# A change to a kernel

A Trainium2 kernel in raw Bass. Each change is traced through the code before it is run; then its result is given, and at the end why.

## The inputs

From the reference program:

~~~python
kernel_name = 'mk_flamingo_gated_d1_seqx_r8_f29c62'
~~~

The reference program's inputs, by name, type and shape:

~~~text
x: float32 [16, 128, 128]
ctx_1024: float32 [16, 77, 128]
g_xattn: float32 [1]
g_ffn: float32 [1]
L0_xattn_Wq: float32 [128, 128]
L0_xattn_Wkv: float32 [128, 256]
L0_xattn_Wproj: float32 [128, 128]
L0_xattn_q_gamma: float32 [8]
L0_xattn_k_gamma: float32 [8]
L0_ffn_Wg: float32 [128, 8]
L0_ffn_bg: float32 [8]
L0_ffn_W1: float32 [8, 128, 512]
L0_ffn_b1: float32 [8, 512]
L0_ffn_W3: float32 [8, 128, 512]
L0_ffn_b3: float32 [8, 512]
L0_ffn_W2: float32 [8, 512, 128]
L0_ffn_b2: float32 [8, 128]
~~~

## The kernel

This version passes the check below. Parts that the changes do not touch are left out, as marked.

~~~python
import concourse.bass as bass
from concourse import mybir
from concourse.alu_op_type import AluOpType as ALU
from contextlib import ExitStack
P = 128
NBATCH = 16
D = 128
HEADS = 16
HD = D // HEADS
KEYS = 77
FF = 512
EXPERTS = 8
CB = 4
CHUNKS = NBATCH // CB
CT = CB * P
FB = FF // P
UNITS = EXPERTS * FB
HG = 4
GROUPS = HEADS // HG
SLOT = 32
VW = HD + 1
VG = 8
VS = VG * VW
# ... lines 24 to 57 stand in the diff
def first_phase():
    return Phase(0, None, 0, ALONE)
# ... lines 60 to 63 left out
def build(nc, x, ctx_in, gx, gf, Wq, Wkv, Wproj, qg, kg, Wg, bg, W1, b1, W3, b3, W2, b2, consts, out):
    f32, f32r = mybir.dt.float32, mybir.dt.float32r
    i32, u32 = mybir.dt.int32, mybir.dt.uint32
    ACT, AX = mybir.ActivationFunctionType, mybir.AxisListType
    with ExitStack() as stack:
        def sb(name, shape, dt=f32):
            return stack.enter_context(nc.sbuf_tensor(name, shape, dt))
# ... lines 71 to 75 left out
        hmask = cst[:, P:P + HG]
# ... lines 77 to 80 left out
        sel = sb("sel", [SLOT, EXPERTS], f32r)
        acc = sb("acc", [P, CT])
# ... lines 83 to 87 left out
        wg = sb("wg", [D, 2, EXPERTS], f32r)
        EW = 3 * FF
        w_hi = sb("w_hi", [P, EXPERTS, EW], f32r)
        w_lo = sb("w_lo", [P, EXPERTS, EW], f32r)
        b1_sb, b3_sb = sb("b1_sb", [P, UNITS]), sb("b3_sb", [P, UNITS])
        bg_sb = sb("bg_sb", [P, EXPERTS])
        WR = 3 * EXPERTS
        b2_raw, b2_d = sb("b2_raw", [WR, D]), sb("b2_d", [WR, D])
        b2_hi, b2_s = sb("b2_hi", [WR, D], f32r), sb("b2_s", [WR, D], f32r)
# ... lines 97 to 102 left out
        pad, one = sb("pad", [P, 1]), sb("one", [P, 1])
        stats = sb("stats", [P, CB, 6])
# ... lines 105 to 111 stand in the diff
        NR = CB * HEADS
        ss = sb("ss", [P, 2 * NR])
        nt1, nt2, rinv = sb("nt1", [P, 2 * NR]), sb("nt2", [P, 2 * NR]), sb("rinv", [P, 2 * NR])
        qn, qhi = sb("qn", [P, CT]), sq.bitcast(f32r)
        kn, khi = sb("kn", [KEYS, CT]), on[0:KEYS, :, :].rearrange("p b d -> p (b d)").bitcast(f32r)
        q_st = sb("q_st", [P, CB, HEADS, SLOT])
        k_st = q_st[0:KEYS]
        qTh = sb("qTh", [D, CT], f32r)
# ... lines 120 to 125 stand in the diff
        oa = sb("oa", [VS, 2 * P])
        rden = sb("rden", [P, HEADS])
        oh, ol = xh, xl
        x2h, x2l = sb("x2h", [D, CT], f32r), sb("x2l", [D, CT], f32r)
        lg, ex, pr = sb("lg", [P, CB, EXPERTS]), sb("ex", [P, CB, EXPERTS]), sb("pr", [P, CB, EXPERTS])
        r4, s4 = sb("r4", [P, CB]), sb("s4", [P, CB])
        top = sb("top", [P, CB, 8])
# ... lines 133 to 136 left out
        c_st = sb("c_st", [P, CB, SLOT])
        cT = sb("cT", [SLOT, CT], f32r)
# ... lines 139 to 147 stand in the diff
        y = bank("y")
        score = [bank("score0"), bank("score1")]
        mix = bank("mix")
# ... lines 151 to 155 left out
        w_hi_done, w_lo_done = sem("w_hi_done"), sem("w_lo_done")
        init_done, tanh_done, b2_hi_done = sem("init_done"), sem("tanh_done"), sem("b2_hi_done")
        gk_done = sem("gk_done")
        link_s = sem("link_s")
        mix_full, mix_free = sem("mix_full"), sem("mix_free")
# ... lines 161 to 164 left out
        qn_done, kn_done, qhi_done, khi_done = sem("qn_done"), sem("kn_done"), sem("qhi_done"), sem("khi_done")
        qdup_done, kdup_done, klo_done = sem("qdup_done"), sem("kdup_done"), sem("klo_done")
        kbd_done, va_done = sem("kbd_done"), sem("va_done")
        pv_half = sem("pv_half")
        shift_done, on_done, oh_done, x1_done = sem("shift_done"), sem("on_done"), sem("oh_done"), sem("x1_done")
        xn2_done, x2h_done = sem("xn2_done"), sem("x2h_done")
        lg_done, ex_done, cst_done = sem("lg_done"), sem("ex_done"), sem("cst_done")
        up_full, gt_full = sem("up_full"), sem("gt_full")
        sil_done, h_done, hh_done, hl_done = sem("sil_done"), sem("h_done"), sem("hh_done"), sem("hl_done")
        y_part, y_free, acc_done, f_full = sem("y_part"), sem("y_free"), sem("acc_done"), sem("f_full")
        block = stack.enter_context(nc.Block())
        def mix_at(ph, name):
            return ph.base + (ph.order.index(name) + 1)
        def mix_before(ph, name):
            return ph.base + ph.order.index(name)
        def score_at(c, kind, b, g):
            return len(SCORE) * c + SCORE[(kind, b, g)] + 1
        def score_bank(kind, b, g):
# ... lines 183 to 188 stand in the diff
        def _(sp):
            sp.dma_start(cst[:, :], consts).then_inc(cst_in, 16)
            sp.dma_start(wq_raw[:, :], Wq).then_inc(small_in, 16)
            sp.dma_start(wkv_raw[:, :], Wkv).then_inc(small_in, 16)
# ... lines 193 to 213 left out
            def load(c):
# ... lines 215 to 221 stand in the diff
                sp.sem_inc(outb_free, 1)
# ... lines 223 to 230 left out
        def _(pool):
            def same(dst, src):
                ones = one[0:src.shape[0], :]
                while len(ones.shape) < len(src.shape):
                    ones = ones.unsqueeze(1)
                return nc.gpsimd.tensor_tensor(dst, src, ones.to_broadcast(list(src.shape)), ALU.mult)
            def split(e):
                pool.wait_ge(w_hi_done, e + 1)
                nc.gpsimd.tensor_tensor(w_lo[:, e, :], w_raw[:, e % 2, :], w_hi[:, e, :].bitcast(f32),
# ... lines 240 to 306 stand in the diff
            act.wait_ge(small_in, 64)
            nc.scalar.copy(wq[:, 0, :], wq_raw[:, :]).then_inc(small_hi, 1)
            nc.scalar.copy(wkv[:, 0, :], wkv_raw[:, :]).then_inc(small_hi, 1)
# ... lines 310 to 315 left out
            nc.scalar.copy(b2_hi[:, :], b2_raw[:, :]).then_inc(b2_hi_done, 1)
            def split(e):
                act.wait_ge(w_in[e % 2], 48 * (e // 2 + 1))
# ... lines 319 to 326 stand in the diff
                        k = score_bank("sc", b, j)
                        act.wait_ge(score_full, score_at(c, "sc", b, j))
                        if b >= 1 and j == 0:
                            act.wait_ge(pv_half, CB * c + b)
                        if b >= 1 and j == 2:
# ... lines 332 to 341 stand in the diff
                    nc.scalar.copy(xh[:, :], mix[:, :]).then_inc(xh_done, 1)
                elif n == "q":
                    nc.scalar.activation(sq[:, :], mix[:, :], ACT.Square).then_inc(qsq_done, 1)
# ... lines 345 to 360 left out
                elif n[:2] == "qS":
                    b = int(n[2:])
                    nc.scalar.copy(qsT[:, b % 2, :, :].rearrange("p i t -> p (i t)"),
                                   mix[:, :]).then_inc(mix_free, 1)
                elif n[:2] == "pv":
# ... lines 366 to 422 stand in the diff
            ve.memset(q_st[:, :, :, :], 0.0).then_inc(init_done, 1)
            ve.memset(c_st[:, :, :], 0.0).then_inc(init_done, 1)
            ve.memset(va[:, :, :, :], 0.0).then_inc(init_done, 1)
            dve.wait_ge(init_done, 3)
            for g in range(2):
# ... lines 428 to 433 stand in the diff
            dve.wait_ge(init_done, 4)
            ve.scalar_tensor_tensor(out=gk[:, :], in0=gk[:, :], scalar=float(HD) ** -0.5, in1=gq[:, :],
                                    op0=ALU.mult, op1=ALU.mult).then_inc(gk_done, 1)
# ... lines 437 to 443 left out
            for k, (raw, hi, lo) in enumerate([(wq_raw[:, :], wq[:, 0, :], wq[:, 1, :]),
# ... lines 445 to 448 left out
                ve.tensor_tensor(lo, raw, hi.bitcast(f32), ALU.subtract).then_inc(small_lo, 1)
            links = [0]
            def link(c, ins):
# ... lines 452 to 466 stand in the diff
                link(c, ve.tensor_scalar(t1.bitcast(i32), v.bitcast(i32), 1, None, ALU.logical_shift_right))
                link(c, ve.tensor_scalar(dst.bitcast(i32), t1.bitcast(i32), -1.0, float(MAGIC), ALU.mult, ALU.add))
# ... lines 469 to 491 left out
            def heads(ap):
                return ap.rearrange("p (h d) -> p h d", d=HD)
            ROOTS = (ss[:, :], rinv[:, :], nt1[:, :], nt2[:, :])
            def attn(ph, n):
# ... lines 496 to 505 left out
                elif n == "xT":
                    dve.wait_ge(xh_done, c + 1)
# ... lines 508 to 514 stand in the diff
                                     ALU.subtract).then_inc(mix_free, 1)
                elif n == "kv1":
# ... lines 517 to 523 stand in the diff
                elif n == "rs1":
                    newton(c, *ROOTS, steps=2)
                elif n == "kn":
                    dve.wait_ge(mix_free, mix_at(ph, "kv1"))
                    rk = rinv[0:KEYS, NR:2 * NR]
                    for b in range(CB):
                        ins = ve.tensor_tensor(heads(kn[:, b * D:(b + 1) * D]), heads(kvr[:, b, 0:D]),
                                               rk[:, b * HEADS:(b + 1) * HEADS].unsqueeze(2)
                                               .to_broadcast([KEYS, HEADS, HD]), ALU.mult)
# ... lines 533 to 535 left out
                elif n == "qn":
                    ve.tensor_tensor(heads(qn[:, :]), heads(qr[:, :]),
                                     rinv[:, 0:NR].unsqueeze(2).to_broadcast([P, NR, HD]), ALU.mult).then_inc(qn_done, 1)
                    dve.wait_ge(kn_done, c + 1)
# ... lines 540 to 561 stand in the diff
                        ve.tensor_reduce(q_st[:, b, HG * g:HG * (g + 1), 3 * HD], src, AX.X, ALU.max,
# ... lines 563 to 578 left out
                elif n == "proj":
                    dve.wait_ge(mix_full, mix_at(ph, "proj"))
                    dve.wait_ge(tanh_done, 1)
                    ve.scalar_tensor_tensor(out=x1_chunk(c), in0=mix[:, :], scalar=gates[:, 0:1],
                                            in1=xc[:, :, :].rearrange("p b d -> p (b d)"),
# ... lines 584 to 596 stand in the diff
                                 ALU.add).then_inc(mix_free, 1)
                dve.wait_ge(mix_free, mix_at(ph, "gate"))
# ... lines 599 to 604 stand in the diff
                link(c, ve.tensor_tensor(pr[:, :, :], ex[:, :, :],
                                         r4[:, :].unsqueeze(2).to_broadcast([P, CB, EXPERTS]), ALU.mult))
                hold()
                for b in range(CB):
                    ins = ve.max(top[:, b, :], pr[:, b, :])
                link(c, ins)
                hold()
                for b in range(CB):
# ... lines 613 to 618 stand in the diff
                link(c, ve.tensor_tensor(top[:, :, 0:2], top[:, :, 0:2],
                                         r4[:, :].unsqueeze(2).to_broadcast([P, CB, 2]), ALU.mult))
                io = iota.unsqueeze(1).to_broadcast([P, CB, EXPERTS])
                for k, e in enumerate((e1, e2)):
                    link(c, ve.tensor_tensor(e[:, :, :], io, topf[:, :, k:k + 1].to_broadcast([P, CB, EXPERTS]),
                                             ALU.is_equal))
                    link(c, ve.tensor_tensor(e[:, :, :], e[:, :, :],
                                             top[:, :, k:k + 1].to_broadcast([P, CB, EXPERTS]), ALU.mult))
                link(c, ve.tensor_tensor(e1[:, :, :], e1[:, :, :], e2[:, :, :], ALU.add))
                link(c, ve.tensor_copy(chi[:, :, :], e1[:, :, :]))
                ve.tensor_copy(c_st[:, :, 0:EXPERTS], chi[:, :, :].bitcast(f32))
                ve.tensor_copy(c_st[:, :, 2 * EXPERTS:3 * EXPERTS], chi[:, :, :].bitcast(f32))
                ve.tensor_tensor(c_st[:, :, EXPERTS:2 * EXPERTS], e1[:, :, :], chi[:, :, :].bitcast(f32),
                                 ALU.subtract).then_inc(cst_done, 1)
            def weigh_y(ph, e):
                c = ph.ffn
                dve.wait_ge(y_part, UNITS * c + FB * (e + 1))
                dve.wait_ge(mix_free, mix_at(ph, f"w{e}"))
                if e == 0:
                    dve.wait_ge(outb_free, c + 1)
# ... lines 639 to 654 stand in the diff
                dve.wait_ge(f_full, c + 1)
# ... lines 656 to 678 stand in the diff
            pe.wait_ge(cst_in, 16)
            pe.wait_ge(small_hi, 5)
            pe.wait_ge(small_lo, 4)
            def three(dst, a_hi, a_lo, b_hi, b_lo, start=True, stop=True):
                nc.tensor.matmul(dst, a_hi, b_hi, start=start, stop=False)
                nc.tensor.matmul(dst, a_lo, b_hi, start=False, stop=False)
                return nc.tensor.matmul(dst, a_hi, b_lo, start=False, stop=stop)
            def turn(dst, src, n):
# ... lines 687 to 698 stand in the diff
                        k = score_bank(kind, b, g)
                        pe.wait_ge(score_free[k], score_before(c, kind, b, g))
# ... lines 701 to 728 left out
                elif n[:2] == "pv":
                    b = int(n[2:])
# ... lines 731 to 736 stand in the diff
                        last = turn(mix[:, b * P:(b + 1) * P], xn[:, b, :], P)
# ... lines 738 to 776 left out
                elif n[:2] == "oT":
                    for g in range(2):
                        last = turn(mix[:, g * VS:(g + 1) * VS], oa[:, g * P:(g + 1) * P], VS)
                elif n == "proj":
# ... lines 781 to 857 stand in the diff
    import concourse.bacc as bacc
# ... lines 859 to 861 left out
    sel = np.zeros((P, EXPERTS), np.float32)
    for e in range(EXPERTS):
        sel[e, e] = 1
        sel[e + EXPERTS, e] = 1
    consts = np.concatenate([
        np.eye(P, dtype=np.float32),
        (np.arange(P)[:, None] // HD % HG == np.arange(HG)[None, :]).astype(np.float32),
        np.tile(np.arange(EXPERTS, dtype=np.float32), (P, 1)),
        (np.arange(P)[:, None] < 2 * EXPERTS).astype(np.float32),
        (np.arange(P)[:, None] >= 2 * EXPERTS).astype(np.float32),
        sel], axis=1)
# ... lines 873 to 887 left out
~~~

## The check

Each version is built for the chip and then run in the instruction-level simulator with its race detector on. The run must end, and the outputs must be finite and agree with the reference within bounds. A version can fail by a data race, a semaphore race, a deadlock, NaN or inf, wrong values, a read of memory that it has not written, or a refusal by the build. The simulator fills memory that was never written with NaN and refuses most reads of bytes that still belong to an earlier tile.

## Change 1, to the kernel above

~~~diff
--- before.py
+++ after.py
@@ -24,34 +24,65 @@
 KVW = 2 * D
 LN_EPS, RMS_EPS, TOP_EPS = 1e-5, 1e-6, 1e-6
 MAGIC = 0x5F3759DF
-BESIDE = [
-    ["ln0"], ["ln1"], ["ln2", "xT"], ["q", "cT"], ["kv0"], ["kv1"], ["rs0"], ["rs1"],
-    ["rs2", "kn"], ["qn"], ["klo", "qT"], ["kT", "kS0"], ["kS1", "kS2"], ["kS3", "qlo"],
-    ["max0"], ["max1"], ["qS0", "sA0", "sB0"], ["qS1"],
-    ["sA1", "pv0", "sB1"], ["max2"], ["oT0", "qS2"],
-    ["sA2", "pv1", "sB2"], ["max3"], ["oT1", "qS3"],
-    ["sA3", "pv2", "sB3"], ["oT2"], ["pv3"], ["oT3"], ["oTT"], ["proj"], [], [],
-]
-STEPS = [n for names in BESIDE for n in names]
-ROUTE = ["x2T", "gate", "wT", "b2"]
-UNIT_GROUPS = {"max": range(4), "sA": range(0, 2), "sB": range(2, 4)}
-OWN = ["ln0", "ln1", "ln2", "rs0", "rs1", "rs2", "kn", "qn", "klo", "qlo"]
-def uses_mix(n):
-    return n not in OWN and n[:-1] not in UNIT_GROUPS
-ALONE = [n for n in STEPS if uses_mix(n)] + ROUTE
-BOTH = []
-for _t, _names in enumerate(BESIDE):
-    BOTH += [f"w{_t // FB}"] if _t % FB == 0 else []
-    BOTH += [n for n in _names if uses_mix(n)]
-BOTH += ROUTE
-LAST = [f"w{e}" for e in range(EXPERTS)]
+LAG = 3
+HB = LAG + 1
+PB = 3
+SCORES = (11.5, 14.5, 17.5, 20.5)
+AT = {
+    "cT": dict(pe=0.5, act=0.5, dve=0.6), "kv0": dict(pe=1.2, act=1.2), "kv1": dict(pe=2.0, act=2.0, dve=3.1),
+    "ln0": dict(dve=0.5), "ln1": dict(dve=1.0), "ln2": dict(dve=1.5),
+    "xT": dict(pe=2.8, act=3.0, dve=3.0), "q": dict(pe=4.0, act=4.0, dve=4.0),
+    "rs0": dict(dve=4.6), "rs1": dict(dve=5.0), "kn": dict(dve=5.6), "qn": dict(dve=6.0),
+    "qT": dict(pe=6.6, act=6.9), "kT": dict(pe=7.0, act=7.0),
+    "oTT": dict(pe=24.2, act=24.2, dve=24.2), "proj": dict(pe=25.0, dve=25.0),
+    "nrm": dict(dve=26.0), "ln3": dict(dve=27.0),
+    "x2T": dict(pe=28.2, act=28.2, dve=28.2), "gate": dict(pe=29.0, act=29.7, dve=29.0),
+    "top": dict(dve=30.2), "comb": dict(dve=30.6), "wT": dict(pe=31.8, act=31.8),
+}
+for _b in range(CB):
+    _u = SCORES[_b]
+    AT[f"klo{_b}"] = dict(dve=6.6 + 0.1 * _b)
+    AT[f"kS{_b}"] = dict(pe=7.6 + 0.6 * _b, act=7.7 + 0.6 * _b)
+    AT[f"qlo{_b}"] = dict(dve=_u - 1.7)
+    AT[f"mA{_b}"] = dict(pe=_u - 1.3, dve=_u - 1.2)
+    AT[f"mB{_b}"] = dict(pe=_u - 0.8, dve=_u - 0.8)
+    AT[f"qS{_b}"] = dict(pe=_u - 0.5, act=_u - 0.5)
+    AT[f"sA{_b}"] = dict(pe=_u, act=_u)
+    AT[f"sB{_b}"] = dict(pe=_u + 0.9, act=_u + 0.1)
+    AT[f"pv{_b}"] = dict(pe=_u + 2.0, act=_u + 2.1)
+    AT[f"oT{_b}"] = dict(pe=_u + 3.1, dve=_u + 3.1)
+    AT[f"kd{_b}"] = dict(pool=6.6 + 0.6 * _b)
+    AT[f"kb{_b}"] = dict(pool=(9.3, 12.0, 15.0, 18.0)[_b])
+    AT[f"va{_b}"] = dict(pool=_u + 0.2)
+    AT[f"qd{_b}"] = dict(pool=_u - 1.6)
+W_AT = (1.6, 5.6, 10.0, 12.6, 15.6, 18.6, 22.0, 26.6)
+SIDE = {f"w{_e}": _t for _e, _t in enumerate(W_AT)}
+SIDE["b2"] = 2.6
+ALL_MIX = ["cT", "kv0", "kv1", "xT", "q", "qT", "kT", "oTT", "proj", "x2T", "gate", "wT"] + \
+    [f"{n}{b}" for n in ("kS", "qS", "pv", "oT") for b in range(CB)]
+def steps_of(engine):
+    return sorted((t[engine], n) for n, t in AT.items() if engine in t)
+def due(engine, slot, late):
+    first = slot + 0.5 * late
+    return [n for t, n in steps_of(engine) if first <= t + 1e-9 < first + 0.5]
+def side_due(slot, late):
+    first = slot + 0.5 * late
+    return [n for n, t in SIDE.items() if first <= t + 1e-9 < first + 0.5]
+UNIT_GROUPS = {"mA": range(0, 2), "mB": range(2, 4), "sA": range(0, 2), "sB": range(2, 4)}
+ALONE, BOTH, LAST = [], [], []
+for _s in range(UNITS):
+    for _late in (0, 1):
+        _a = [n for n in due("pe", _s, _late) if n in ALL_MIX]
+        ALONE += _a
+        BOTH += _a + side_due(_s, _late)
+        LAST += side_due(_s, _late)
 SCORE = {}
-for _n in STEPS:
+for _, _n in steps_of("pe"):
     for _g in UNIT_GROUPS.get(_n[:-1], ()):
-        SCORE[("max" if _n[:3] == "max" else "sc", int(_n[-1]), _g)] = len(SCORE)
+        SCORE[("max" if _n[0] == "m" else "sc", int(_n[-1]), _g)] = len(SCORE)
 NSCORE = len(SCORE) // 2
-SPLIT_AT = ["ln1", "xT", "cT", "kv1", "rs1", "qn", "kS1", "qlo"]
-NLINK = 66
+HIGH_AT = ["cT", "kv0", "kv1", "xT", "kT", "kS1", "kS3", "qS0"]
+NLINK = 67
 class Phase:
     def __init__(self, attn, ffn, base, order):
         self.attn, self.ffn, self.base, self.order = attn, ffn, base, order
@@ -105,7 +136,6 @@
         mv = sb("mv", [P, CB, 2])
         xn = sb("xn", [P, CB, D])
         xh, xl = sb("xh", [D, CT], f32r), sb("xl", [D, CT], f32r)
-        ch, cl = sb("ch", [D, CB * KEYS], f32r), sb("cl", [D, CB * KEYS], f32r)
         qr, sq = sb("qr", [P, CT]), xn[:, :, :].rearrange("p b d -> p (b d)")
         on = sb("on", [P, CB, D])
         kvr, ksq = sb("kvr", [KEYS, CB, KVW]), on[0:KEYS, :, :]
@@ -120,6 +150,7 @@
         kT = qr[:, 0:CB * KEYS]
         k_bd = sb("k_bd", [D, CB, HG, KEYS], f32r)
         ksT = sb("ksT", [P, CB, GROUPS, KEYS], f32r)
+        ch, cl = (ksT[:, b, :, :].rearrange("p i t -> p (i t)") for b in range(2))
         qsT = sb("qsT", [P, 2, GROUPS, P], f32r)
         probs = sb("probs", [KEYS, HG, GROUPS, P])
         va = sb("va", [KEYS, 1, 2, VG * (VS + VW)])
@@ -139,9 +170,10 @@
         cbc = sb("cbc", [P, 2, CT])
         arena = sb("arena", [P, 2 * EW])
         w_raw = arena[:, :].rearrange("p (k w) -> p k w", k=2)
-        sil, hf, yt = (arena[:, k * 2 * CT:(k + 1) * 2 * CT].rearrange("p (k t) -> p k t", k=2) for k in range(3))
+        hf = arena[:, 0:HB * CT].rearrange("p (k t) -> p k t", k=HB)
+        yt = arena[:, HB * CT:(HB + 2) * CT].rearrange("p (k t) -> p k t", k=2)
         outb = yt[:, 0, :]
-        hh, hl = sb("hh", [P, 2, CT], f32r), sb("hl", [P, 2, CT], f32r)
+        hh, hl = sb("hh", [P, PB, CT], f32r), sb("hl", [P, PB, CT], f32r)
         def bank(name):
             return stack.enter_context(nc.psum_tensor(name, [P, 512], f32))
         up, gt = [bank("up0"), bank("up1")], [bank("gt0"), bank("gt1")]
@@ -183,6 +215,10 @@
             return SCORE[(kind, b, g)] % 2
         def score_before(c, kind, b, g):
             return NSCORE * c + SCORE[(kind, b, g)] // 2
+        def y_reads(c, n):
+            return (EXPERTS + 1) * c + n + 1
+        def units(c, n):
+            return UNITS * c + n
         def x1_chunk(c):
             return x1[:, bass.ds((c % 2) * CT, CT)]
         @block.sync
@@ -215,7 +251,7 @@
                 sp.dma_start(xc[:, :, :], x[bass.ds(c * CB, CB), :, :].rearrange("b p d -> p b d")).then_inc(x_in, 16)
                 sp.dma_start(cc[:, :, :], ctx_in[bass.ds(c * CB, CB), :, :].rearrange("b p d -> p b d")).then_inc(c_in, 16)
             def store(c):
-                sp.wait_ge(y_free, (EXPERTS + 1) * c + EXPERTS + 1)
+                sp.wait_ge(y_free, y_reads(c, EXPERTS + 1))
                 sp.dma_start(out[bass.ds(c * CB, CB), :, :].rearrange("b p d -> p b d"),
                              outb.rearrange("p (b d) -> p b d", b=CB)).then_inc(out_done, 16)
                 sp.wait_ge(out_done, 16 * c + 16)
@@ -240,67 +276,76 @@
                                         ALU.subtract).then_inc(w_lo_done, 1)
             def heads(ap):
                 return ap.rearrange("p (h d) -> p h d", d=HD)
-            def values(ph, b):
-                for g in range(2):
-                    src = kvr[:, b, D:2 * D].rearrange("p (i g j d) -> p i g j d", i=GROUPS, g=2, d=HD)[:, :, g]
-                    dst = va[:, 0, g, :].rearrange("p (i j s) -> p i j s", i=GROUPS, j=2)[:, :, :, 0:HD]
-                    same(dst, src).then_inc(va_done, 1)
             def attn(ph, n):
-                c = ph.attn
-                if n == "klo":
+                c, b = ph.attn, int(n[-1])
+                if n[:2] == "kd":
                     pool.wait_ge(khi_done, c + 1)
-                    for b in range(CB):
-                        src = heads(khi[:, b * D:(b + 1) * D].bitcast(f32))
-                        same(k_st[:, b, :, 0:HD], src).then_inc(kdup_done, 1)
-                        same(k_st[:, b, :, HD:2 * HD], src).then_inc(kdup_done, 1)
-                elif n == "kT":
+                    src = heads(khi[:, b * D:(b + 1) * D].bitcast(f32))
+                    same(k_st[:, b, :, 0:HD], src).then_inc(kdup_done, 1)
+                    same(k_st[:, b, :, HD:2 * HD], src).then_inc(kdup_done, 1)
+                elif n[:2] == "kb":
                     pool.wait_ge(mix_free, mix_at(ph, "kT"))
-                    for b in range(CB):
-                        kb = kT[:, b * KEYS:(b + 1) * KEYS]
-                        nc.gpsimd.tensor_tensor(
-                            k_bd[:, b, :, :], kb.unsqueeze(1).to_broadcast([D, HG, KEYS]),
-                            hmask.unsqueeze(2).to_broadcast([D, HG, KEYS]), ALU.mult).then_inc(kbd_done, 1)
-                    values(ph, 0)
-                elif n == "qlo":
+                    nc.gpsimd.tensor_tensor(
+                        k_bd[:, b, :, :], kT[:, b * KEYS:(b + 1) * KEYS].unsqueeze(1).to_broadcast([D, HG, KEYS]),
+                        hmask.unsqueeze(2).to_broadcast([D, HG, KEYS]), ALU.mult).then_inc(kbd_done, 1)
+                elif n[:2] == "va":
+                    if b == 0:
+                        pool.wait_ge(mix_free, mix_at(ph, "kv1"))
+                    else:
+                        pool.wait_ge(mix_full, mix_at(ph, f"pv{b - 1}"))
+                    for g in range(2):
+                        src = kvr[:, b, D:2 * D].rearrange("p (i g j d) -> p i g j d", i=GROUPS, g=2, d=HD)[:, :, g]
+                        dst = va[:, 0, g, :].rearrange("p (i j s) -> p i j s", i=GROUPS, j=2)[:, :, :, 0:HD]
+                        same(dst, src).then_inc(va_done, 1)
+                elif n[:2] == "qd":
                     pool.wait_ge(mix_full, mix_at(ph, "kS3"))
-                    for b in range(CB):
-                        src = heads(qhi[:, b * D:(b + 1) * D].bitcast(f32))
-                        same(q_st[:, b, :, 0:HD], src).then_inc(qdup_done, 1)
-                        same(q_st[:, b, :, 2 * HD:3 * HD], src).then_inc(qdup_done, 1)
-                elif n[:2] == "pv" and n != f"pv{CB - 1}":
-                    pool.wait_ge(mix_full, mix_at(ph, n))
-                    values(ph, int(n[2:]) + 1)
-            def ffn(ph, t):
-                c, (e, f) = ph.ffn, divmod(t, FB)
-                pool.wait_ge(hh_done, UNITS * c + t + 1)
-                if t >= 2:
-                    pool.wait_ge(y_part, UNITS * c + t - 1)
-                nc.gpsimd.tensor_tensor(hl[:, t % 2, :], hf[:, t % 2, :], hh[:, t % 2, :].bitcast(f32),
+                    pool.wait_ge(qhi_done, c + 1)
+                    src = heads(qhi[:, b * D:(b + 1) * D].bitcast(f32))
+                    same(q_st[:, b, :, 0:HD], src).then_inc(qdup_done, 1)
+                    same(q_st[:, b, :, 2 * HD:3 * HD], src).then_inc(qdup_done, 1)
+            def low(c, t):
+                pool.wait_ge(hh_done, units(c, t + 1))
+                nc.gpsimd.tensor_tensor(hl[:, t % PB, :], hf[:, t % HB, :], hh[:, t % PB, :].bitcast(f32),
                                         ALU.subtract).then_inc(hl_done, 1)
-                if t >= FB and f == 2:
-                    add_y(ph, e - 1)
             def add_y(ph, e):
                 c = ph.ffn
-                pool.wait_ge(y_free, (EXPERTS + 1) * c + e + 1)
-                if e > 0:
+                pool.wait_ge(y_free, y_reads(c, e + 1))
+                if e == 0:
+                    pool.wait_ge(mix_free, mix_at(ph, "b2"))
+                else:
                     pool.wait_ge(acc_done, EXPERTS * c + e)
                 nc.gpsimd.tensor_tensor(acc[:, :], acc[:, :], yt[:, e % 2, :], ALU.add).then_inc(acc_done, 1)
+            def ffn(ph, s):
+                for late in (0, 1):
+                    if late:
+                        t = s + LAG - 1
+                        if t < UNITS:
+                            low(ph.ffn, t)
+                        elif ph.attn is not None:
+                            low(ph.attn, t - UNITS)
+                        if s % FB == 0 and s > 0:
+                            add_y(ph, s // FB - 1)
+                    if ph.attn is not None:
+                        for n in due("pool", s, late):
+                            attn(ph, n)
             pool.wait_ge(init_done, 4)
             ph = first_phase()
-            for n in STEPS:
+            for e in range(3):
+                split(e)
+            for k, (_, n) in enumerate(steps_of("pool")):
                 attn(ph, n)
-                if n in SPLIT_AT:
-                    split(SPLIT_AT.index(n))
+                if k < 5:
+                    split(3 + k)
+            for t in range(LAG - 1):
+                low(0, t)
             with pool.Fori(0, CHUNKS - 1) as i:
                 ph = middle_phase(i)
-                for t in range(UNITS):
-                    ffn(ph, t)
-                    for n in BESIDE[t]:
-                        attn(ph, n)
+                for s in range(UNITS):
+                    ffn(ph, s)
                 add_y(ph, EXPERTS - 1)
             ph = last_phase()
-            for t in range(UNITS):
-                ffn(ph, t)
+            for s in range(UNITS):
+                ffn(ph, s)
             add_y(ph, EXPERTS - 1)
         @block.scalar
         def _(act):
@@ -319,8 +364,6 @@
                 nc.scalar.copy(w_hi[:, e, :], w_raw[:, e % 2, :]).then_inc(w_hi_done, 1)
             def attn(ph, n):
                 c = ph.attn
-                if n in OWN or n[:3] == "max":
-                    return
                 if n[:2] in ("sA", "sB"):
                     b = int(n[2:])
                     for j in UNIT_GROUPS[n[:2]]:
@@ -332,10 +375,10 @@
                             act.wait_ge(mix_full, mix_at(ph, f"pv{b - 1}"))
                         nc.scalar.activation(probs[:, j, :, :].rearrange("p i t -> p (i t)"),
                                              score[k][0:KEYS, :], ACT.Exp).then_inc(score_free[k], 1)
-                    if n[:2] == "sB" and b >= 1:
-                        nc.scalar.copy(oa[:, :], mix[0:VS, 0:2 * P]).then_inc(mix_free, 1)
                     return
-                if n[:2] == "pv" and n != f"pv{CB - 1}":
+                if n == "gate":
+                    act.wait_ge(lg_done, c + 1)
+                    nc.scalar.activation(ex[:, :, :], lg[:, :, :], ACT.Exp).then_inc(ex_done, 1)
                     return
                 act.wait_ge(mix_full, mix_at(ph, n))
                 if n == "xT":
@@ -366,57 +409,64 @@
                     nc.scalar.copy(oa[:, :], mix[0:VS, 0:2 * P]).then_inc(mix_free, 1)
                 elif n == "oTT":
                     nc.scalar.copy(oh[:, :], mix[:, :]).then_inc(oh_done, 1)
-            def route(ph):
-                c = ph.attn
-                act.wait_ge(mix_full, mix_at(ph, "x2T"))
-                act.wait_ge(gt_full, UNITS * c)
-                nc.scalar.copy(x2h[:, :], mix[:, :]).then_inc(x2h_done, 1)
-                act.wait_ge(lg_done, c + 1)
-                nc.scalar.activation(ex[:, :, :], lg[:, :, :], ACT.Exp).then_inc(ex_done, 1)
-                act.wait_ge(mix_full, mix_at(ph, "wT"))
-                nc.scalar.copy(cT[:, :], mix[0:SLOT, :]).then_inc(mix_free, 1)
-                act.wait_ge(mix_full, mix_at(ph, "b2"))
-                act.wait_ge(f_full, c)
-                nc.scalar.copy(acc[:, :], mix[:, :]).then_inc(mix_free, 1)
-            def spread(ph, e):
-                act.wait_ge(mix_full, mix_at(ph, f"w{e}"))
+                elif n == "x2T":
+                    act.wait_ge(gt_full, UNITS * c)
+                    nc.scalar.copy(x2h[:, :], mix[:, :]).then_inc(x2h_done, 1)
+                elif n == "wT":
+                    nc.scalar.copy(cT[:, :], mix[0:SLOT, :]).then_inc(mix_free, 1)
+            def spread(ph, n):
+                act.wait_ge(mix_full, mix_at(ph, n))
+                if n == "b2":
+                    act.wait_ge(y_free, y_reads(ph.ffn, 0))
+                    nc.scalar.copy(acc[:, :], mix[:, :]).then_inc(mix_free, 1)
+                    return
+                e = int(n[1:])
                 if e >= 2:
-                    act.wait_ge(y_free, (EXPERTS + 1) * ph.ffn + e - 1)
+                    act.wait_ge(y_free, y_reads(ph.ffn, e - 1))
                 nc.scalar.copy(cbc[:, e % 2, :], mix[:, :]).then_inc(mix_free, 1)
-            def high(ph, t):
-                act.wait_ge(h_done, UNITS * ph.ffn + t + 1)
-                if t >= 2:
-                    act.wait_ge(y_part, UNITS * ph.ffn + t - 1)
-                nc.scalar.copy(hh[:, t % 2, :], hf[:, t % 2, :]).then_inc(hh_done, 1)
-            def ffn(ph, t):
-                c = ph.ffn
-                if t % FB == 0:
-                    spread(ph, t // FB)
-                act.wait_ge(up_full, UNITS * c + t + 1)
-                if t >= 2:
-                    act.wait_ge(h_done, UNITS * c + t - 1)
-                nc.scalar.activation(sil[:, t % 2, :], up[t % 2][:, :], ACT.Silu,
+            def silu(c, t, fresh=False):
+                act.wait_ge(up_full, units(c, t + 1))
+                if not fresh or t >= HB:
+                    act.wait_ge(hl_done, units(c, t + 1 - HB))
+                nc.scalar.activation(hf[:, t % HB, :], up[t % 2][:, :], ACT.Silu,
                                      bias=b1_sb[:, t:t + 1]).then_inc(sil_done, 1)
+            def high(c, t, fresh=False):
+                act.wait_ge(h_done, units(c, t + 1))
+                if t >= PB:
+                    act.wait_ge(y_part, units(c, t + 1 - PB))
+                elif t < 2 and not fresh:
+                    act.wait_ge(y_part, units(c, t - 1))
+                nc.scalar.copy(hh[:, t % PB, :], hf[:, t % HB, :]).then_inc(hh_done, 1)
+            def ffn(ph, s):
+                c, nxt = ph.ffn, ph.attn
+                for late in (0, 1):
+                    for part, t in ((high, s + LAG - 1),) if late else ((silu, s + LAG),):
+                        if t < UNITS:
+                            part(c, t)
+                        elif nxt is not None:
+                            part(nxt, t - UNITS)
+                    if nxt is not None:
+                        for n in due("act", s, late):
+                            attn(ph, n)
+                    for n in side_due(s, late):
+                        spread(ph, n)
+            ph = first_phase()
+            for _, n in steps_of("act"):
+                attn(ph, n)
+                if n in HIGH_AT:
+                    split(HIGH_AT.index(n))
+            act.wait_ge(w_lo_done, EXPERTS)
+            for t in range(LAG):
+                silu(0, t, fresh=True)
                 if t >= 1:
-                    high(ph, t - 1)
-            ph = first_phase()
-            for n in STEPS:
-                attn(ph, n)
-                if n in SPLIT_AT:
-                    split(SPLIT_AT.index(n))
-            route(ph)
+                    high(0, t - 1, fresh=True)
             with act.Fori(0, CHUNKS - 1) as i:
                 ph = middle_phase(i)
-                for t in range(UNITS):
-                    ffn(ph, t)
-                    for n in BESIDE[t]:
-                        attn(ph, n)
-                high(ph, UNITS - 1)
-                route(ph)
+                for s in range(UNITS):
+                    ffn(ph, s)
             ph = last_phase()
-            for t in range(UNITS):
-                ffn(ph, t)
-            high(ph, UNITS - 1)
+            for s in range(UNITS):
+                ffn(ph, s)
         @block.vector
         def _(dve):
             ve = nc.vector
@@ -428,6 +478,7 @@
                 ve.memset(va[:, 0, g, :].rearrange("p (h s) -> p h s", h=VG)[:, :, HD:HD + 1], 1.0)
             ve.memset(one[:, :], 1.0)
             ve.memset(pad[:, :], 0.0).then_inc(outb_free, 1)
+            ve.memset(rden[:, :], 0.0).then_inc(y_free, 1)
             ve.memset(ss[:, :], 1.0).then_inc(init_done, 1)
             dve.wait_ge(bias_in, 160)
             dve.wait_ge(cst_in, 16)
@@ -452,15 +503,6 @@
                 links[0] += 1
                 ins.then_inc(link_s, 1)
                 dve.wait_ge(link_s, NLINK * c + links[0])
-            def inv_sqrt(c, v, dst, t1, t2):
-                link(c, ve.tensor_scalar(t1.bitcast(i32), v.bitcast(i32), 1, None, ALU.logical_shift_right))
-                link(c, ve.tensor_scalar(dst.bitcast(i32), t1.bitcast(i32), -1.0, float(MAGIC), ALU.mult, ALU.add))
-                link(c, ve.tensor_scalar(v, v, -0.5, None, ALU.mult))
-                for _ in range(3):
-                    link(c, ve.tensor_tensor(t1, dst, dst, ALU.mult))
-                    link(c, ve.tensor_tensor(t2, t1, v, ALU.mult))
-                    link(c, ve.scalar_tensor_tensor(out=dst, in0=t2, scalar=1.5, in1=dst,
-                                                    op0=ALU.add, op1=ALU.mult))
             def hold():
                 return ve.memset(pad[:, :], 0.0)
             def guess(c, v, dst, t1):
@@ -508,7 +550,8 @@
                     ve.tensor_tensor(xl[:, :], mix[:, :], xh[:, :].bitcast(f32), ALU.subtract).then_inc(mix_free, 1)
                 elif n == "q":
                     dve.wait_ge(qsq_done, c + 1)
-                    ve.tensor_reduce(ss[:, 0:NR], heads(sq[:, :]), AX.X, ALU.add)
+                    link(c, ve.tensor_reduce(ss[:, 0:NR], heads(sq[:, :]), AX.X, ALU.add))
+                    link(c, ve.tensor_scalar(ss[:, :], ss[:, :], 1.0 / HD, RMS_EPS, ALU.mult, ALU.add))
                 elif n == "cT":
                     dve.wait_ge(ch_done, c + 1)
                     ve.tensor_tensor(cl[:, :], mix[:, 0:CB * KEYS], ch[:, :].bitcast(f32),
@@ -517,7 +560,6 @@
                     dve.wait_ge(ksq_done, 2 * c + 2)
                     link(c, ve.tensor_reduce(ss[0:KEYS, NR:2 * NR],
                                              heads(ksq[:, :, :].rearrange("p b d -> p (b d)")), AX.X, ALU.add))
-                    link(c, ve.tensor_scalar(ss[:, :], ss[:, :], 1.0 / HD, RMS_EPS, ALU.mult, ALU.add))
                 elif n == "rs0":
                     guess(c, *ROOTS[0:3])
                     newton(c, *ROOTS, steps=1)
@@ -540,22 +582,21 @@
                     ve.tensor_copy(khi[:, :], kn[:, :]).then_inc(khi_done, 1)
                     dve.wait_ge(qn_done, c + 1)
                     ve.tensor_copy(qhi[:, :], qn[:, :]).then_inc(qhi_done, 1)
-                elif n == "klo":
+                elif n[:3] == "klo":
+                    b = int(n[3:])
                     dve.wait_ge(khi_done, c + 1)
-                    for b in range(CB):
-                        ve.tensor_tensor(k_st[:, b, :, 2 * HD:3 * HD], heads(kn[:, b * D:(b + 1) * D]),
-                                         heads(khi[:, b * D:(b + 1) * D].bitcast(f32)),
-                                         ALU.subtract).then_inc(klo_done, 1)
-                elif n == "qlo":
+                    ve.tensor_tensor(k_st[:, b, :, 2 * HD:3 * HD], heads(kn[:, b * D:(b + 1) * D]),
+                                     heads(khi[:, b * D:(b + 1) * D].bitcast(f32)),
+                                     ALU.subtract).then_inc(klo_done, 1)
+                elif n[:3] == "qlo":
+                    b = int(n[3:])
                     dve.wait_ge(qhi_done, c + 1)
                     dve.wait_ge(mix_full, mix_at(ph, "kS3"))
-                    for b in range(CB):
-                        ve.tensor_tensor(q_st[:, b, :, HD:2 * HD], heads(qn[:, b * D:(b + 1) * D]),
-                                         heads(qhi[:, b * D:(b + 1) * D].bitcast(f32)),
-                                         ALU.subtract)
-                elif n[:3] == "max":
-                    b = int(n[3:])
-                    for g in range(GROUPS):
+                    ve.tensor_tensor(q_st[:, b, :, HD:2 * HD], heads(qn[:, b * D:(b + 1) * D]),
+                                     heads(qhi[:, b * D:(b + 1) * D].bitcast(f32)), ALU.subtract)
+                elif n[:2] in ("mA", "mB"):
+                    b = int(n[2:])
+                    for g in UNIT_GROUPS[n[:2]]:
                         k = score_bank("max", b, g)
                         dve.wait_ge(score_full, score_at(c, "max", b, g))
                         src = score[k][:, 0:HG * KEYS].rearrange("p (h t) -> p h t", h=HG)
@@ -584,13 +625,27 @@
                                             op0=ALU.mult, op1=ALU.add).then_inc(mix_free, 1)
                     dve.wait_ge(mix_free, mix_at(ph, "proj"))
                     hold().then_inc(x1_done, 1)
+                elif n == "nrm":
                     moments(c, x1_chunk(c).rearrange("p (b d) -> p b d", b=CB))
+                elif n == "ln3":
                     newton(c, *NORM)
                     normed(x1_chunk(c).rearrange("p (b d) -> p b d", b=CB)).then_inc(xn2_done, 1)
-            def route(ph):
+                elif n in ("x2T", "gate", "top", "comb"):
+                    route(ph, n)
+            def route(ph, n):
                 c = ph.attn
-                dve.wait_ge(x2h_done, c + 1)
-                ve.tensor_tensor(x2l[:, :], mix[:, :], x2h[:, :].bitcast(f32), ALU.subtract).then_inc(mix_free, 1)
+                if n == "x2T":
+                    dve.wait_ge(x2h_done, c + 1)
+                    ve.tensor_tensor(x2l[:, :], mix[:, :], x2h[:, :].bitcast(f32),
+                                     ALU.subtract).then_inc(mix_free, 1)
+                elif n == "gate":
+                    logits(ph)
+                elif n == "top":
+                    top_two(ph)
+                else:
+                    combine(ph)
+            def logits(ph):
+                c = ph.attn
                 dve.wait_ge(mix_full, mix_at(ph, "gate"))
                 ve.tensor_tensor(lg[:, :, :], mix[:, 0:CB * EXPERTS].rearrange("p (b e) -> p b e", b=CB),
                                  bg_sb[:, :].unsqueeze(1).to_broadcast([P, CB, EXPERTS]),
@@ -599,6 +654,8 @@
                 link(c, ve.tensor_reduce(r4[:, :], lg[:, :, :], AX.X, ALU.max))
                 ve.tensor_tensor(lg[:, :, :], lg[:, :, :], r4[:, :].unsqueeze(2).to_broadcast([P, CB, EXPERTS]),
                                  ALU.subtract).then_inc(lg_done, 1)
+            def top_two(ph):
+                c = ph.attn
                 dve.wait_ge(ex_done, c + 1)
                 link(c, ve.tensor_reduce(s4[:, :], ex[:, :, :], AX.X, ALU.add))
                 link(c, ve.reciprocal(r4[:, :], s4[:, :]))
@@ -613,6 +670,8 @@
                     ins = ve.max_index(topi[:, b, :], top[:, b, :], pr[:, b, :])
                 link(c, ins)
                 link(c, ve.tensor_copy(topf[:, :, 0:2], topi[:, :, 0:2]))
+            def combine(ph):
+                c = ph.attn
                 link(c, ve.tensor_tensor(s4[:, :], top[:, :, 0], top[:, :, 1], ALU.add))
                 link(c, ve.tensor_scalar(s4[:, :], s4[:, :], TOP_EPS, None, ALU.add))
                 link(c, ve.reciprocal(r4[:, :], s4[:, :]))
@@ -639,16 +698,22 @@
                 if e >= 2:
                     dve.wait_ge(acc_done, EXPERTS * c + e - 1)
                 ve.tensor_tensor(yt[:, e % 2, :], y[:, :], cbc[:, e % 2, :], ALU.mult).then_inc(y_free, 1)
-            def ffn(ph, t):
-                c, (e, f) = ph.ffn, divmod(t, FB)
-                dve.wait_ge(gt_full, UNITS * c + t + 1)
-                dve.wait_ge(sil_done, UNITS * c + t + 1)
-                if t >= 2:
-                    dve.wait_ge(hl_done, UNITS * c + t - 1)
-                ve.scalar_tensor_tensor(out=hf[:, t % 2, :], in0=gt[t % 2][:, :], scalar=b3_sb[:, t:t + 1],
-                                        in1=sil[:, t % 2, :], op0=ALU.add, op1=ALU.mult).then_inc(h_done, 1)
-                if t >= FB and f == 2:
-                    weigh_y(ph, e - 1)
+            def hidden(c, t):
+                dve.wait_ge(gt_full, units(c, t + 1))
+                dve.wait_ge(sil_done, units(c, t + 1))
+                ve.scalar_tensor_tensor(out=hf[:, t % HB, :], in0=gt[t % 2][:, :], scalar=b3_sb[:, t:t + 1],
+                                        in1=hf[:, t % HB, :], op0=ALU.add, op1=ALU.mult).then_inc(h_done, 1)
+            def ffn(ph, s):
+                if s + LAG < UNITS:
+                    hidden(ph.ffn, s + LAG)
+                elif ph.attn is not None:
+                    hidden(ph.attn, s + LAG - UNITS)
+                for late in (0, 1):
+                    if late and s % FB == FB - 1 and s < UNITS - 1:
+                        weigh_y(ph, s // FB)
+                    if ph.attn is not None:
+                        for n in due("dve", s, late):
+                            attn(ph, n)
             def finish(ph):
                 c = ph.ffn
                 weigh_y(ph, EXPERTS - 1)
@@ -656,23 +721,21 @@
                 ve.scalar_tensor_tensor(out=outb, in0=y[:, :], scalar=gates[:, 1:2], in1=x1_chunk(c),
                                         op0=ALU.mult, op1=ALU.add).then_inc(y_free, 1)
             ph = first_phase()
-            for n in STEPS:
+            for _, n in steps_of("dve"):
                 attn(ph, n)
-            route(ph)
             assert links[0] == NLINK, links[0]
+            for t in range(LAG):
+                hidden(0, t)
             with dve.Fori(0, CHUNKS - 1) as i:
                 ph = middle_phase(i)
                 links[0] = 0
-                for t in range(UNITS):
-                    ffn(ph, t)
-                    for n in BESIDE[t]:
-                        attn(ph, n)
+                for s in range(UNITS):
+                    ffn(ph, s)
                 finish(ph)
-                route(ph)
             assert links[0] == NLINK, links[0]
             ph = last_phase()
-            for t in range(UNITS):
-                ffn(ph, t)
+            for s in range(UNITS):
+                ffn(ph, s)
             finish(ph)
         @block.tensor
         def _(pe):
@@ -687,12 +750,10 @@
                 return nc.tensor.transpose(dst, src, ident[0:n, 0:n])
             def attn(ph, n):
                 c = ph.attn
-                if n in OWN:
-                    return
                 if n[:-1] in UNIT_GROUPS:
-                    kind, b = "max" if n[:3] == "max" else "sc", int(n[-1])
-                    if kind == "max" and b == 0:
-                        pe.wait_ge(kbd_done, CB * c + CB)
+                    kind, b = "max" if n[0] == "m" else "sc", int(n[-1])
+                    if kind == "max":
+                        pe.wait_ge(kbd_done, CB * c + b + 1)
                     if n[:2] == "sA":
                         pe.wait_ge(mix_free, mix_at(ph, f"qS{b}"))
                     for g in UNIT_GROUPS[n[:-1]]:
@@ -731,6 +792,10 @@
                     for g in (2, 3):
                         pe.wait_ge(score_free[score_bank("sc", b, g)], score_before(c, "sc", b, g) + 1)
                     pe.wait_ge(va_done, 2 * CB * c + 2 * (b + 1))
+                elif n == "x2T":
+                    pe.wait_ge(xn2_done, c + 1)
+                elif n == "wT":
+                    pe.wait_ge(cst_done, c + 1)
                 pe.wait_ge(mix_free, mix_before(ph, n))
                 if n == "xT":
                     for b in range(CB):
@@ -781,77 +846,78 @@
                     for b in range(CB):
                         s = slice(b * P, (b + 1) * P)
                         last = three(mix[:, s], oh[:, s], ol[:, s], wp[:, 0, :], wp[:, 1, :])
+                elif n == "x2T":
+                    for b in range(CB):
+                        last = turn(mix[:, b * P:(b + 1) * P], xn[:, b, :], P)
+                elif n == "gate":
+                    for b in range(CB):
+                        s = slice(b * P, (b + 1) * P)
+                        last = three(mix[:, b * EXPERTS:(b + 1) * EXPERTS], x2h[:, s], x2l[:, s],
+                                     wg[:, 0, :], wg[:, 1, :])
+                elif n == "wT":
+                    for b in range(CB):
+                        last = turn(mix[0:SLOT, b * P:(b + 1) * P], c_st[:, b, :], P)
                 last.then_inc(mix_full, 1)
-            def route(ph):
-                c = ph.attn
-                for n in ROUTE:
-                    if n == "x2T":
-                        pe.wait_ge(xn2_done, c + 1)
-                    elif n == "wT":
-                        pe.wait_ge(cst_done, c + 1)
-                    elif n == "b2":
-                        pe.wait_ge(gk_done, 4)
-                    pe.wait_ge(mix_free, mix_before(ph, n))
-                    if n == "x2T":
-                        for b in range(CB):
-                            last = turn(mix[:, b * P:(b + 1) * P], xn[:, b, :], P)
-                    elif n == "gate":
-                        for b in range(CB):
-                            s = slice(b * P, (b + 1) * P)
-                            last = three(mix[:, b * EXPERTS:(b + 1) * EXPERTS], x2h[:, s], x2l[:, s],
-                                         wg[:, 0, :], wg[:, 1, :])
-                    elif n == "wT":
-                        for b in range(CB):
-                            last = turn(mix[0:SLOT, b * P:(b + 1) * P], c_st[:, b, :], P)
-                    if n == "b2":
-                        last = nc.tensor.matmul(mix[:, :], b2_s[:, :], cT[0:WR, :], start=True, stop=True)
-                    last.then_inc(mix_full, 1)
-            LAG = 2
+            def side(ph, n):
+                pe.wait_ge(mix_free, mix_before(ph, n))
+                if n == "b2":
+                    pe.wait_ge(gk_done, 4)
+                    ins = nc.tensor.matmul(mix[:, :], b2_s[:, :], cT[0:WR, :], start=True, stop=True)
+                else:
+                    e = int(n[1:])
+                    ins = nc.tensor.matmul(mix[:, :], sel[0:16, e:e + 1].to_broadcast([16, P]), cT[0:16, :],
+                                           start=True, stop=True)
+                ins.then_inc(mix_full, 1)
+            def hidden(c, t, fresh=False):
+                e, f = divmod(t, FB)
+                for k, (bank_, full, free) in enumerate([(up[t % 2], up_full, sil_done),
+                                                         (gt[t % 2], gt_full, h_done)]):
+                    if not fresh or t >= 2:
+                        pe.wait_ge(free, units(c, t - 1))
+                    s = slice(k * FF + f * P, k * FF + (f + 1) * P)
+                    three(bank_[:, :], w_hi[:, e, s], w_lo[:, e, s], x2h[:, :], x2l[:, :]).then_inc(full, 1)
             def down(ph, t):
                 c, (e, f) = ph.ffn, divmod(t, FB)
-                pe.wait_ge(hl_done, UNITS * c + t + 1)
-                if f == 0 and e > 0:
-                    pe.wait_ge(y_free, (EXPERTS + 1) * c + e)
+                pe.wait_ge(hl_done, units(c, t + 1))
+                if f == 0:
+                    pe.wait_ge(y_free, y_reads(c, e))
                 s = slice(2 * FF + f * P, 2 * FF + (f + 1) * P)
-                three(y[:, :], w_hi[:, e, s], w_lo[:, e, s], hh[:, t % 2, :], hl[:, t % 2, :],
+                three(y[:, :], w_hi[:, e, s], w_lo[:, e, s], hh[:, t % PB, :], hl[:, t % PB, :],
                       start=(f == 0), stop=(f == FB - 1)).then_inc(y_part, 1)
-            def ffn(ph, t):
-                c, (e, f) = ph.ffn, divmod(t, FB)
-                if f == 0:
-                    pe.wait_ge(mix_free, mix_before(ph, f"w{e}"))
-                    nc.tensor.matmul(mix[:, :], sel[0:16, e:e + 1].to_broadcast([16, P]), cT[0:16, :],
-                                     start=True, stop=True).then_inc(mix_full, 1)
-                for k, (bank_, full, free) in enumerate([(up[t % 2], up_full, sil_done),
-                                                         (gt[t % 2], gt_full, h_done)]):
-                    if t >= 2:
-                        pe.wait_ge(free, UNITS * c + t - 1)
-                    s = slice(k * FF + f * P, k * FF + (f + 1) * P)
-                    three(bank_[:, :], w_hi[:, e, s], w_lo[:, e, s], x2h[:, :], x2l[:, :]).then_inc(full, 1)
-                if t >= LAG:
-                    down(ph, t - LAG)
+            def ffn(ph, s):
+                if s + LAG < UNITS:
+                    hidden(ph.ffn, s + LAG)
+                elif ph.attn is not None:
+                    if s + LAG == UNITS:
+                        pe.wait_ge(mix_free, mix_at(ph, "x2T"))
+                    hidden(ph.attn, s + LAG - UNITS)
+                for late in (0, 1):
+                    if late:
+                        down(ph, s)
+                    if ph.attn is not None:
+                        for n in due("pe", s, late):
+                            attn(ph, n)
+                    for n in side_due(s, late):
+                        side(ph, n)
             def finish(ph):
-                for t in range(UNITS - LAG, UNITS):
-                    down(ph, t)
                 pe.wait_ge(acc_done, EXPERTS * ph.ffn + EXPERTS)
                 for b in range(CB):
                     last = turn(y[:, b * P:(b + 1) * P], acc[:, b * P:(b + 1) * P], P)
                 last.then_inc(f_full, 1)
             ph = first_phase()
-            for n in STEPS:
+            for _, n in steps_of("pe"):
                 attn(ph, n)
-            route(ph)
             pe.wait_ge(w_lo_done, EXPERTS)
+            for t in range(LAG):
+                hidden(0, t, fresh=True)
             with pe.Fori(0, CHUNKS - 1) as i:
                 ph = middle_phase(i)
-                for t in range(UNITS):
-                    ffn(ph, t)
-                    for n in BESIDE[t]:
-                        attn(ph, n)
+                for s in range(UNITS):
+                    ffn(ph, s)
                 finish(ph)
-                route(ph)
             ph = last_phase()
-            for t in range(UNITS):
-                ffn(ph, t)
+            for s in range(UNITS):
+                ffn(ph, s)
             finish(ph)
 def kernel(**inputs):
     import numpy as np
~~~

### Trace

1. Hunks in order.
- Constants: `BESIDE`/`STEPS` give way to `AT`, `SIDE`, `LAG=3`, `HB=4`, `PB=3`. `ALONE`, `BOTH`, `LAST` and `SCORE` are rebuilt, `HIGH_AT` replaces `SPLIT_AT`, and `NLINK` is 67.
- Buffers: `ch`/`cl` become views of `ksT`; `sil` goes and `hf` has 4 slots; `hh`/`hl` have 3.
- SP: `y_reads` is used in `store`.
- Pool: steps are per batch (`kd`, `kb`, `va`, `qd`), with `low`, `add_y` and a new order of `split`.
- Activation: `gate`, `x2T` and `wT` become steps; `spread` takes over `b2`; `silu` and `high` run ahead.
- Vector: one more `y_free` increment at start, `inv_sqrt` removed, steps and route split up.
- PE: `side`, `hidden` and `down` are separate, and `b2` moves into the FFN phase.

2. Do the `ch`/`cl` views fit? `ksT[:, b, :, :]` holds 4*77 = 308 floats, and `ch` held CB*KEYS = 308. The new `cT` copy follows `mix_full` for `cT`. PE matmuls complete in program order, so the previous chunk's score matmuls on `ksT` are complete by then. `kS0` overwrites `ch` after `mix_full` of `kS0`, which comes after the `kv1` matmuls on the same queue. The views hold.

3. `hf` plus `yt`: HB*CT + 2*CT = 6*512 = 3072 floats, and `arena` has 2*1536 = 3072. It fits exactly. The raw weights share it, so the `hf` writes must follow the splits whose raw weights they overwrite, and `act.wait_ge(w_lo_done, EXPERTS)` stands before `silu(0, 0)`.

4. `y_free` starts at 1 through the `rden` memset. `down` at e=0, c=0 waits for `y_reads(0,0)` = 1, which is met. `weigh_y` e=0 brings 2, and `down` e=1 waits for 2. After 8 weighs the value is 9, and `finish` brings 10 = `y_reads(0,9)`, which `store` awaits. The next chunk starts at `y_reads(1,0)` = 10. The counts agree.

5. `NLINK`: the added link is the `ss` scaling moved from `kv1` to `q`, plus a link around the `q` reduction: kv1 −1, q +2, net +1, so 66 becomes 67. In sorted Vector order `kv1` (3.1) comes before `q` (4.0), so the scaling follows both reductions.

6. First phase, weight splits on Pool. The printed loop does `split(0..2)`, then for k = 0..4 `attn` followed by `split(3 + k)`. Sorted Pool times are kd0 6.6, kd1 7.2, kd2 7.8, kd3 8.4, kb0 9.3, qd0 9.9 (11.5 − 1.6), va0 11.7, and so on. So k=4 is `kb0`, and `split(7)` is issued directly after it, before `qd0`.

7. `split(7)` on Pool begins with `pool.wait_ge(w_hi_done, e + 1)`, a wait for 8. The eighth increment is Activation's `split(7)`, issued after the step at `HIGH_AT[7]`, namely `qS0`. Activation order is cT, kv0, kv1, xT, q, qT, kT, kS0..kS3, qS0. The printed `act.wait_ge(mix_full, mix_at(ph, n))` makes Activation wait for PE's `qS0`.

8. Does PE's `qS0` need `qd0`? It transposes `q_st`, whose columns 0:HD and 2HD:3HD are written by `qd0` with `qdup_done`. The PE wait for it is in lines left out. If it stands there, the cycle is Pool `split(7)` → Activation `qS0` → PE `qS0` → Pool `qd0`, which is queued behind `split(7)`. The wait itself is not visible, so a second place that rests on printed lines only is worth finding.

9. Earlier splits for comparison: `split(5)` after `kd2` needs Activation at `kS1`, which needs kd1, already issued. `split(6)` after `kd3` needs `kS3`, which needs kd3, already issued. Only `split(7)` is caught.

10. Middle phase, order of `mix`. PE times: cT 0.5, kv0 1.2, w0 1.6, kv1 2.0, xT 2.8, b2 2.6. Steps are bucketed by half slots, and within one the attention steps go first: `BOTH += _a + side_due(_s, _late)`. Slot 2 late covers 2.5 to 3.0 and holds both `xT` (2.8) and `b2` (2.6). So `BOTH` has xT and then b2, and PE issues them so.

11. Activation in the same half slot: `due("act", 2, 1)` looks for times in [2.5, 3.0). `xT` has act=3.0, so it falls in slot 3 early. `side_due(2, 1)` returns `b2`. Activation therefore calls `spread(ph, "b2")` before `attn(ph, "xT")`.

12. `spread` begins with `act.wait_ge(mix_full, mix_at(ph, n))`. With `BOTH` = cT, kv0, w0, kv1, xT, b2, that asks for base + 6. PE's `side` begins with `pe.wait_ge(mix_free, mix_before(ph, n))`, base + 5, which includes `xT`'s release. Can `xT` be released without Activation? Its `mix_free` comes from Vector's `xl` subtraction behind `dve.wait_ge(xh_done, c + 1)`, and `xh_done` comes from Activation's `nc.scalar.copy(xh[:, :], mix[:, :])` in step `xT`, queued behind the blocked `spread`. The cycle is Activation b2 → PE b2 → Vector xT → Activation xT. Every line is printed, and no increment from elsewhere fills the count, since each mix step releases once.

13. Does the first phase avoid this? `ALONE` has no `b2`, so that cycle needs the loop body; the one of steps 6 to 8 sits in the prologue. Other side steps: w0 1.6, w1 5.6, w2 10.0, w3 12.6, w4 15.6, w5 18.6, w6 22.0 and w7 26.6 share a half slot with no mix step on PE, and the Activation and Vector parts of every mix step before them fall in earlier half slots, so they do not cross.

14. Remaining slots: `hidden` reuses `up[t%2]` after `sil_done` ≥ t−1 and `gt[t%2]` after `h_done` ≥ t−1. `high` waits for `y_part` t+1−3 before reusing a `PB` slot. `silu` waits for `hl_done` t+1−4 before reusing an `HB` slot. These close.

15. Weighing: the wait cycle in the middle phase is certain on every schedule and follows from printed lines. A likely one lies earlier, in the prologue, and is of the same kind. No race or bad value was found ahead of them. The forecast is that the engines stop waiting on each other.

Verdict before the run: it deadlocks (chance of passing: 3 in 100).

### Result

The version failed with a data race.

~~~text
RaceCondition: Single-core race (core 0)
READ(qr) without proper synchronization with prior op WRITE(qr) which is Activation instruction #19, but this READ is only synchronized with Activation instructions through #18.
Prior Instruction I-601 : ACT TensorCopy out=[dt.float32@qr_set:[[512, 128], [1, 512]]] in=[dt.float32@mix_set:[[512, 128], [1, 512]]]  update:S[mix_free]++1
Current Instruction I-1529 : DVE TensorTensor out=[dt.float32@qn_set:[[512, 128], [1, 512]]] in=[dt.float32@qr_set:[[512, 128], [1, 512]], dt.float32@rinv_set:[[128, 128], [1, 64], [0, 8]]] op=AluOpType.mult  update:S[qn_done]++1
~~~

## Trying a fix

Vector's `qn` product reads `qr`, ordered only through Activation instruction #18. Activation's #19 copies `mix` into `qr`, likely in the left-out tail of step `q`, and releases `mix_free`. `qsq_done` covers only the square. Formerly `kn` waited for `mix_at(ph, "kv1")`, after `q`, covering the copy. The new `AT` puts `kv1` at 2.0 and `q` at 4.0, so that wait no longer does. `qn` itself must wait for `mix_at(ph, "q")`; `kn` does not need it. Order slips from trace steps 8 and 12 are mended too. `HIGH_AT` moves the last splits before `qS0`. `b2` moves to 3.2: if only Activation's `xT` moved, PE `b2` in slot 2 would await Vector `xT` behind `hidden` of slot 3, itself behind PE `b2`.

~~~diff
--- before.py
+++ after.py
@@ -58,5 +58,5 @@
 W_AT = (1.6, 5.6, 10.0, 12.6, 15.6, 18.6, 22.0, 26.6)
 SIDE = {f"w{_e}": _t for _e, _t in enumerate(W_AT)}
-SIDE["b2"] = 2.6
+SIDE["b2"] = 3.2
 ALL_MIX = ["cT", "kv0", "kv1", "xT", "q", "qT", "kT", "oTT", "proj", "x2T", "gate", "wT"] + \
     [f"{n}{b}" for n in ("kS", "qS", "pv", "oT") for b in range(CB)]
@@ -82,5 +82,5 @@
         SCORE[("max" if _n[0] == "m" else "sc", int(_n[-1]), _g)] = len(SCORE)
 NSCORE = len(SCORE) // 2
-HIGH_AT = ["cT", "kv0", "kv1", "xT", "kT", "kS1", "kS3", "qS0"]
+HIGH_AT = ["cT", "kv0", "kv1", "xT", "q", "qT", "kT", "kS0"]
 NLINK = 67
 class Phase:
@@ -577,4 +577,5 @@
                                      gk[:, :].unsqueeze(1).to_broadcast([KEYS, NR, HD]), ALU.mult).then_inc(kn_done, 1)
                 elif n == "qn":
+                    dve.wait_ge(mix_free, mix_at(ph, "q"))
                     ve.tensor_tensor(heads(qn[:, :]), heads(qr[:, :]),
                                      rinv[:, 0:NR].unsqueeze(2).to_broadcast([P, NR, HD]), ALU.mult).then_inc(qn_done, 1)
~~~

The new wait orders the product after the `qr` copy, whose release needs nothing from `qn`. All eight splits now finish by `kS0`; the split reuse chain needs only earlier `kd` steps. `b2` follows `xT` on PE and Activation in slot 3, and still precedes `w1`. Counts and space are unchanged. The remaining risk is a left-out wait, such as a load condition, that rests on the old order. Chance of passing: 72 in 100.

The patched version passed the check.

The run confirms the three hunks together: the race is gone and no cycle stopped the engines; it was not run on a chip. The added wait cures the race. No run tested the `HIGH_AT` and `b2` hunks alone, and the `HIGH_AT` hunk rests on a likely, left-out `qdup_done` wait. That all eight splits "finish by `kS0`" is too strong: Activation issues its `split(7)` directly after `kS0`, and Pool's still follows `kb0`. What matters is that Activation's `split(7)` stands before `qS0` in its queue. Given up are the later places of some splits, and `b2` at 2.6. The wait in `kn` could name `q` instead.

## Why change 1 failed

The deciding rule, from the Trainium skill's architecture overview, is that engines run in parallel and only semaphores order them. A chip would be exposed too. The links and Newton steps between may let the copy finish in practice (not run), but they guarantee nothing.

Before the change `BESIDE` put `q` before `kv1` in the `mix` order, and the count of `mix_free` only rises, so the wait in `kn` stood for both steps.

The cycle over `b2` follows another rule: where each engine works through its queue in order, a wait must not need work that stands behind it in its own queue, whether directly or through other engines. The split cycle breaks the same rule if PE's `qS0` waits for `qdup_done` in the lines left out.

The trace in hindsight. What step 5 says is true, but it stopped short. It recorded that "`kv1` (3.1) comes before `q` (4.0)" and used that only for the `ss` scaling and `NLINK`. It did not ask whether waits naming `kv1` still covered everything they had covered. No step visited `kn` or `qn`, so step 15's "No race or bad value was found ahead of them" came from not looking there.

The cycle of steps 10 to 12 recounts correctly from printed lines. The one of steps 6 to 8 is likely, as step 8 itself says of PE's wait. Neither was seen in a run, since the race was reported first. The patched version has neither: `b2` stands at 3.2, after `xT` on both engines, and `HIGH_AT` ends at `kS0`, ahead of `qS0`.

To carry over. When steps sharing one cumulative semaphore are reordered, list every wait that names a step by position and check which buffers it used to cover through earlier steps; here a wait for `kv1` silently stood for `q` as well.
